# A change to a kernel

A Trainium2 kernel in raw Bass. Each change is traced through the code before it is run; then its result is given, and at the end why.

## The inputs

From the reference program:

~~~python
kernel_name = 'mk_xattn_ffn_d1_seqx_r4_d2e53b'
~~~

The reference program's inputs, by name, type and shape:

~~~text
x: float32 [4, 1024, 256]
ctx_1024: float32 [4, 154, 256]
mask_1x1xSxS2_bk0: bool [1, 1, 1024, 154]
L0_xattn_W_q: float32 [256, 256]
L0_xattn_W_k: float32 [256, 256]
L0_xattn_W_v: float32 [256, 256]
L0_xattn_W_o: float32 [256, 256]
L0_ffn_router_w: float32 [8, 256]
L0_ffn_lora_down: float32 [8, 16, 256]
L0_ffn_lora_up: float32 [8, 256, 16]
~~~

## The kernel

This version passes the check below. Parts that the changes do not touch are left out, as marked.

~~~python
from contextlib import ExitStack
import concourse.bass as bass
from concourse import mybir
F32 = mybir.dt.float32
BF16 = mybir.dt.bfloat16
F16 = mybir.dt.float16
U8 = mybir.dt.uint8
I32 = mybir.dt.int32
ALU = mybir.AluOpType
ACT = mybir.ActivationFunctionType
X = mybir.AxisListType.X
D, H, HD = 256, 16, 16
NB, S, SK = 4, 1024, 154
E, R = 8, 16
P = 128
QB = 512
NJ = QB // P
NBLK = NB * S // QB
KC = D // P
# ... lines 20 to 25 left out
VW = 3 * HD + 1
HG = H // 2
VG = 2 * HG * VW
NT = 10
NK = 2 * NT
HPB = 3
NU = (H + HPB - 1) // HPB
# ... lines 33 to 42 stand in the diff
    def at(self, d):
        return Blk(self.i, self.o + d)
    def row(self):
        return self.i * (2 * QB) + self.o * QB
def build(nc, x, ctxT, mask, maskT, wqT, wkT, wvT, woT, routerT, downT, upT, ident, tri, out):
    with ExitStack() as es:
        def sb(name, shape, dt=F32):
            return es.enter_context(nc.sbuf_tensor(name, shape, dt))
# ... lines 51 to 68 left out
        cin = sb("cin", [P, KC, SK])
# ... lines 70 to 78 left out
        xin = [sb(f"xin{s}", [P, NJ, D]) for s in range(2)]
        xres = [sb(f"xres{s}", [P, NJ, D]) for s in range(2)]
# ... lines 81 to 92 left out
        xnT = sb("xnT", [P, KC, QB])
        qp = sb("qp", [P, 3, 2, QB], BF16)
        qr = sb("qr", [P, 2, QB])
        qst = [sb(f"qst{s}", [NMAX, H, QB], BF16) for s in range(2)]
        negm = sb("negm", [P, NJ, H])
        nms = sb("nms", [P, NJ, H])
# ... lines 99 to 105 stand in the diff
        rden = sb("rden", [P, 2, HG])
        on = sb("on", [P, NJ, D])
        oT = sb("oT", [P, KC, QB])
        x1 = sb("x1", [P, NJ, D])
        x2 = sb("x2", [P, NJ, D])
        z = sb("z", [P, NJ, D])
        x2T = sb("x2T", [P, KC, QB])
        dn = sb("dn", [P, QB])
# ... lines 114 to 122 left out
        ps_t = [psum(f"ps_t{k}") for k in range(2)]
# ... lines 124 to 133 left out
        ctx_in = sem("ctx_in")
        tail_copied = sem("tail_copied")
        x_in = [sem(f"x_in{s}") for s in range(2)]
        xres_in = [sem(f"xres_in{s}") for s in range(2)]
# ... lines 138 to 140 left out
        d_full = [sem(f"d_full{k}") for k in range(2)]
# ... lines 142 to 145 left out
        xn_ready = sem("xn_ready")
# ... lines 147 to 176 left out
        x1_ready = sem("x1_ready")
# ... lines 178 to 187 left out
        def val(b, f):
            if isinstance(b.i, int):
                return f(2 * b.i + b.o)
            at1, at2 = f(2 + b.o), f(4 + b.o)
            return b.i * (at2 - at1) + (2 * at1 - at2)
        def wait(eng, s, v):
            if not isinstance(v, int) or v > 0:
                eng.wait_ge(s, v)
        def hold(eng, s, v):
            wait(eng, s, v)
            eng.sem_inc(passed, 1)
# ... lines 199 to 201 left out
        def plan_kv(b):
            for n, k in (("k0", 0), ("k1", 1), ("v0", 0), ("v1", 1)):
                use(n, 2 * b, k)
        def plan_project(t):
            for n, k in (("xT0", 0), ("xT1", 1), ("q0", 0), ("q1", 1)):
                use(n, t, k)
        def plan_finish(t, part):
# ... lines 209 to 218 left out
            use("up0", t, 1)
            use("up1", t, 0)
        plan_kv(0)
        plan_project(0)
# ... lines 223 to 232 stand in the diff
                plan_finish(t - 1, 1)
            if t + 1 < NBLK:
                use("nmT", t + 1, 1)
        plan_finish(NBLK - 1, 0)
        plan_finish(NBLK - 1, 1)
        ordinal, bank_of, seen = {}, {}, [0, 0]
        for n, t, k in uses:
            seen[k] += 1
            ordinal[n, t] = seen[k]
            bank_of[n] = k
        def nth(b, name):
            return val(b, lambda t: ordinal[name, t])
        def fill(pe, b, name):
            k = bank_of[name]
            wait(pe, d_free[k], val(b, lambda t: ordinal[name, t] - 1))
            return ps_d[k]
        def full(eng, b, name):
            k = bank_of[name]
            eng.wait_ge(d_full[k], nth(b, name))
            return ps_d[k]
        def pb_count(n, on_pool):
            whole, rest = divmod(n, NK)
            mine = [k for k in range(NK) if (k in POOL_TILES) == on_pool]
            return whole * len(mine) + sum(k < rest for k in mine)
        def tile_of(k):
            g, kk = divmod(k, NT)
            return g, kk, kk // 5, kk % 5
        class Slot:
            def __init__(self, b, first, last):
                self.b = b
                self.has_finish = not (first and b.par == 0)
                self.has_project = not last
                self.has_maxima = not (last and b.par == 1)
                self.has_kv = not last and b.par == 0
                self.nxt, self.prj, self.fin = b.at(1), b.at(2), b.at(-1)
# ... lines 268 to 274 left out
                slot(Slot(Blk(NB - 1, s), False, True))
        UNITS = [(kb, j) for kb in range(NU) for j in range(NJ)]
        def units_at(k):
            return UNITS[2 * (k - 6):2 * (k - 6) + 2] if 6 <= k < 18 else []
# ... lines 279 to 298 stand in the diff
                hold(sp, t_full, val(b, lambda t: NK * (t - 2) + NT * (g + 1) if t >= 2 else 0))
                for hh in range(4 * g, 4 * g + 4):
                    for part, slot in ((0, 0), (1, 3), (2, 5)):
                        sp.dma_start(qst[s][16 * slot:16 * slot + 16, 2 * hh:2 * hh + 2, :],
                                     qp[16 * hh:16 * hh + 16, part, :, :]).then_inc(q_heads[s][g], 16)
                hold(sp, q_heads[s][g], val(b, lambda t: 16 * 12 * (t // 2 + 1)))
# ... lines 305 to 308 left out
            def stack_k(b):
                hold(sp, k3_ready, val(b, lambda t: 2 * (t // 2 + 1)))
                sp.dma_start(kdram, kp[:]).then_inc(k_dram, 16)
                hold(sp, s_full, val(b, lambda t: len(UNITS) * t))
                for g in range(2):
                    hold(sp, kst_c_in[g], val(b, lambda t: 16 * (t // 2)))
                hold(sp, k_dram, val(b, lambda t: 16 * (t // 2 + 1)))
# ... lines 316 to 319 left out
            def keys_to_attend(b, g):
                hold(sp, kst_n_in, val(b, lambda t: 16 * 6 * (t // 2 + 1)))
                hold(sp, t_full, val(b, lambda t: NK * (t - 1) + NT * (g + 1) if t else 0))
                sp.dma_start(kst_c[:, HG * g:HG * g + HG, :], kst_n[:, HG * g:HG * g + HG, :]
                             ).then_inc(kst_c_in[g], 16)
                hold(sp, v3_ready, val(b, lambda t: 5 * (t // 2 + 1)))
                hold(sp, o_full, val(b, lambda t: 2 * NJ * (t - 1) + NJ * (g + 1) if t else 0))
                sp.dma_start(v_c[:, g, :], v_n[:, g, :]).then_inc(v_c_in[g], 16)
            def max_rows(b):
                hold(sp, d_free[1], nth(b, "nmT"))
                for part in range(3):
# ... lines 331 to 343 stand in the diff
            for q in range(4):
                sp.dma_start(mtt8[32 * q:32 * q + TAIL, :], maskT[P:SK, :]).then_inc(masks_in, 16)
            sp.wait_ge(dve_cleared, 3)
# ... lines 347 to 355 left out
            sp.dma_start(tri_sb[:], tri).then_inc(late_consts_in, 16)
            for g in range(2):
                stack_q(b0.at(1), g)
# ... lines 359 to 370 stand in the diff
                    keys_to_attend(b.at(1), 0)
                if sl.has_maxima:
                    max_rows(sl.nxt)
                if sl.has_kv:
                    stack_k(b.at(2))
                if sl.has_project:
                    stack_q(sl.prj, 1)
                if b.par == 1 and sl.has_project:
                    keys_to_attend(b.at(1), 1)
# ... lines 380 to 382 left out
        def _(pool):
            order = [("ln1", 0), ("ln1", 1)]
            for t in range(NBLK):
                order += [("ln1", t + 2)] * (t + 2 < NBLK) + [("ln2", t - 1)] * (t > 0)
            order.append(("ln2", NBLK - 1))
            steps_of_norm = 4 * NEWTON + 1
            def scales(b, name, mv, var, rstd, nmr, stats_ready, ready):
                pool.wait_ge(stats_ready, val(b, lambda t: t + 1))
                n = 0
                for _ in range(NEWTON):
                    for what in range(4):
# ... lines 394 to 403 left out
                        hold(pool, pool_step, val(b, lambda t: 1 + steps_of_norm * order.index((name, t)) + n))
                pool.tensor_tensor(nmr[:], mv[:, :, 0], rstd[:], ALU.mult).then_inc(pool_step, 1)
                hold(pool, pool_step, val(b, lambda t: 1 + steps_of_norm * order.index((name, t)) + n + 1))
                pool.tensor_scalar(nmr[:], nmr[:], -1.0, None, ALU.mult).then_inc(ready, 1)
            def scales1(b):
                scales(b, "ln1", mv, var, rstd, nmr, ln1_stats, ln1_scale)
            def scales2(b):
                scales(b, "ln2", mv2, var2, rstd2, nmr2, ln2_stats, ln2_scale)
            def copy_tail(b):
                pool.wait_ge(ctx_in, val(b, lambda t: 16 * (t // 2 + 1)))
                hold(pool, d_full[1], val(b, lambda t: ordinal["v1", t - 2] if t >= 2 else 0))
                for c in range(KC):
                    ins = pool.tensor_copy(ctail[:, c, :, 0:TAIL],
                                           cin[:, c, P:SK].unsqueeze(1).broadcast_to([P, 4, TAIL]))
                ins.then_inc(tail_copied, 1)
            def residual(b, k):
# ... lines 420 to 426 stand in the diff
                if g == 0 and j == 0:
                    wait(pool, d_full[1], val(b, lambda t: ordinal["oT1", t - 1] if t else 0))
                pool.tensor_tensor(on[:, j, P * g:P * g + P].rearrange("p (h d) -> p h d", d=HD),
                                   osum[:, j % 2], rden[:, j % 2].unsqueeze(2).broadcast_to([P, HG, HD]),
                                   ALU.mult).then_inc(on_ready, 1)
            def add_norms(b):
                pool.wait_ge(x2_ready, val(b, lambda t: NJ * (t + 1)))
                wait(pool, y_ready, val(b, lambda t: 2 * t))
# ... lines 435 to 442 left out
            def slot(sl):
                for k in range(NK):
                    if k == 3 and sl.has_project:
# ... lines 446 to 456 stand in the diff
                for j in range(NJ):
                    normalise(sl.b, 1, j)
            run(pool, slot)
            scales2(Blk(NB, -1))
# ... lines 461 to 473 stand in the diff
            def norm1(b):
                act.wait_ge(ln1_scale, val(b, lambda t: t + 1))
                wait(act, d_full[1], val(b, lambda t: ordinal["xT1", t - 1] if t else 0))
                for j in range(NJ):
                    act.activation(xn[:, j, :], xin[b.par][:, j, :], ACT.Identity, bias=nmr[:, j:j + 1],
                                   scale=rstd[:, j:j + 1]).then_inc(xn_ready, 1)
            def norm2(b):
                act.wait_ge(ln2_scale, val(b, lambda t: t + 1))
                wait(act, d_full[1], val(b, lambda t: ordinal["x2T1", t - 1] if t else 0))
                wait(act, z_ready, val(b, lambda t: t))
                for j in range(NJ):
                    act.activation(x2[:, j, :], x1[:, j, :], ACT.Identity, bias=nmr2[:, j:j + 1],
                                   scale=rstd2[:, j:j + 1]).then_inc(x2_ready, 1)
            def xT(b):
                for c in range(KC):
                    src = full(act, b, f"xT{c}")
                    if c == 0:
                        wait(act, d_full[1], val(b, lambda t: ordinal["q1", t - 1] if t else 0))
                    act.copy(xnT[:, c, :], src[:]).then_inc(d_free[c], 1)
            def q1(b):
                for m in range(2):
                    src = full(act, b, f"q{m}")
                    if m == 0:
                        for g in range(2):
                            wait(act, q_heads[(b.par + 1) % 2][g],
                                 val(b, lambda t: 16 * 12 * ((t - 1) // 2 + 1) if t else 0))
                    act.activation(qp[:, 0, m, :], src[:], ACT.Copy, scale=SCALE).then_inc(q1_ready, 1)
            def q2(b):
                for m in range(2):
                    act.wait_ge(qr_ready, val(b, lambda t: 2 * t + m + 1))
                    act.copy(qp[:, 1, m, :], qr[:, m, :]).then_inc(q2_ready, 1)
            def k1(b):
                for m in range(2):
                    src = full(act, b, f"k{m}")
                    if m == 0:
                        wait(act, k_dram, val(b, lambda t: 16 * (t // 2)))
                        if isinstance(b.i, int) and b.i == 0 and b.o == 0:
                            act.wait_ge(pool_cleared, 2)
                    act.copy(kp[:, 0, m, 0:SK], src[:, 0:SK]).then_inc(k1_ready, 1)
            def k2(b):
                for m in range(2):
                    act.wait_ge(kr_ready, val(b, lambda t: 2 * (t // 2) + m + 1))
                    act.copy(kp[:, 1, m, 0:SK], kr[:, m, :]).then_inc(k2_ready, 1)
# ... lines 517 to 519 left out
            def v1(b):
                src = full(act, b, "v0")
                for g in range(2):
                    wait(act, v_c_in[g], val(b, lambda t: 16 * (t // 2)))
# ... lines 524 to 528 left out
                src = full(act, b, "v1")
# ... lines 530 to 538 left out
            def v2(b):
                act.wait_ge(vr_ready, val(b, lambda t: 2 * (t // 2) + 1))
                for g in range(2):
                    ins = act.copy(v_main(1)[:, g], vr[:, 0, P * g:P * g + P].rearrange("p (h d) -> p h d", d=HD))
                ins.then_inc(v2_ready, 1)
                act.wait_ge(vr_ready, val(b, lambda t: 2 * (t // 2) + 2))
                for q in range(4):
                    ins = act.copy(v_tail(q, 1), vt_in(vr[32 * q:32 * q + 32, 1, :], q))
                ins.then_inc(v2_ready, 1)
            def nm_out(b):
                src = full(act, b, "nmT")
                wait(act, nm_rows[(b.par + 1) % 2], val(b, lambda t: 48 * ((t - 1) // 2 + 1) if t else 0))
                act.copy(nmT[:], src[0:3 * H, 0:QB // 2].bitcast(BF16)).then_inc(d_free[1], 1)
            def oT_out(b):
                for c in range(KC):
                    src = full(act, b, f"oT{c}")
                    if c == 0:
                        wait(act, d_full[1], val(b, lambda t: ordinal["wo1", t - 1] if t else 0))
                    act.copy(oT[:, c, :], src[:]).then_inc(d_free[c], 1)
            def x2T_out(b):
                for c in range(KC):
                    src = full(act, b, f"x2T{c}")
                    if c == 0:
                        wait(act, d_full[0], val(b, lambda t: ordinal["down", t - 1] if t else 0))
                    act.copy(x2T[:, c, :], src[:]).then_inc(d_free[c], 1)
            def gate_exp(b):
                act.wait_ge(g_diff, val(b, lambda t: t // 2 + 1))
                act.activation(g_sel[:, 2, :], g_sel[:, 1, :], ACT.Exp).then_inc(g_exp, 1)
            def dn_out(b):
                src = full(act, b, "down")
                act.wait_ge(g_col_ready, val(b, lambda t: t // 2 + 1))
                wait(act, d_full[0], val(b, lambda t: ordinal["up1", t - 1] if t else 0))
                act.activation(dn[:], src[:], ACT.Copy, scale=g_col[:, 0:1]).then_inc(d_free[0], 1)
            def store(b):
                act.wait_ge(y_ready, val(b, lambda t: 2 * (t + 1)))
# ... lines 574 to 579 stand in the diff
            v1(b0)
            v2(b0)
            xT(b0)
            q1(b0)
            q2(b0)
            norm1(b0.at(1))
            xT(b0.at(1))
            q1(b0.at(1))
# ... lines 588 to 624 stand in the diff
            norm2(last)
            x2T_out(last)
            dn_out(last)
            store(last)
        @block.vector
        def _(dve):
            order, done = [], {}
            STEPS = {"ln1": 2 * NJ + 2, "ln2": 2 * NJ + 2, "parts": 4, "gate_a": 8, "gate_b": 3}
            def plan(name, t):
                order.append((name, t))
            plan("ln1", 0)
            plan("ln1", 1)
            plan("parts", 0)
            for t in range(NBLK):
                if t + 2 < NBLK:
                    plan("ln1", t + 2)
                if t > 0:
                    plan("ln2", t - 1)
                    if (t - 1) % 2 == 0:
                        plan("gate_a", t - 1)
                        plan("gate_b", t - 1)
# ... lines 646 to 672 left out
            def ln1(b):
                dve.wait_ge(x_in[b.par], val(b, lambda t: 16 * (t // 2 + 1)))
                wait(dve, xn_ready, val(b, lambda t: NJ * t))
                layer_stats(b, "ln1", xin[b.par], stats, mv, var, rstd, ln1_stats)
            def ln2(b):
                wait(dve, x2_ready, val(b, lambda t: NJ * t))
                dve.wait_ge(x1_ready, val(b, lambda t: 2 * (t + 1)))
                layer_stats(b, "ln2", x1, stats2, mv2, var2, rstd2, ln2_stats)
            def q_rest(b):
                for m in range(2):
                    dve.wait_ge(q1_ready, val(b, lambda t: 2 * t + m + 1))
                    wait(dve, q3_ready, val(b, lambda t: 2 * t))
                    wait(dve, q2_ready, val(b, lambda t: 2 * t))
                    dve.scalar_tensor_tensor(qr[:, m, :], ps_d[m][:], SCALE, qp[:, 0, m, :], ALU.mult,
                                             ALU.subtract).then_inc(qr_ready, 1)
                    dve.wait_ge(qr_ready, val(b, lambda t: 2 * t + m + 1))
                    dve.sem_inc(d_free[m], 1)
            def q3(b):
                for m in range(2):
                    dve.wait_ge(q2_ready, val(b, lambda t: 2 * t + m + 1))
                    dve.tensor_tensor(qp[:, 2, m, :], qr[:, m, :], qp[:, 1, m, :], ALU.subtract
                                      ).then_inc(q3_ready, 1)
            def k_rest(b):
                for m in range(2):
                    dve.wait_ge(k1_ready, val(b, lambda t: 2 * (t // 2) + m + 1))
                    wait(dve, k3_ready, val(b, lambda t: 2 * (t // 2)))
                    dve.tensor_tensor(kr[:, m, :], ps_d[m][:, 0:SK], kp[:, 0, m, 0:SK], ALU.subtract
                                      ).then_inc(kr_ready, 1)
                    dve.wait_ge(kr_ready, val(b, lambda t: 2 * (t // 2) + m + 1))
                    dve.sem_inc(d_free[m], 1)
            def k3(b):
                for m in range(2):
                    dve.wait_ge(k2_ready, val(b, lambda t: 2 * (t // 2) + m + 1))
                    dve.tensor_tensor(kp[:, 2, m, 0:SK], kr[:, m, :], kp[:, 1, m, 0:SK], ALU.subtract
                                      ).then_inc(k3_ready, 1)
# ... lines 708 to 716 left out
            def v_rest(b):
# ... lines 718 to 731 left out
            def v3(b):
                dve.wait_ge(v2_ready, val(b, lambda t: 2 * (t // 2) + 1))
                for g in range(2):
                    ins = dve.tensor_tensor(v_main(g, 2), heads(vr[:, 0, P * g:P * g + P]), v_main(g, 1),
                                            ALU.subtract)
                ins.then_inc(v3_ready, 1)
                dve.wait_ge(v2_ready, val(b, lambda t: 2 * (t // 2) + 2))
                for q in range(4):
                    dve.tensor_tensor(v_tail(q, 2), vt_in(vr[32 * q:32 * q + 32, 1, :], q), v_tail(q, 1),
                                      ALU.subtract).then_inc(v3_ready, 1)
# ... lines 742 to 748 left out
            def max_parts(b):
                dve.wait_ge(s_free, val(b, lambda t: len(UNITS) * (t + 1)))
                wait(dve, d_full[1], val(b, lambda t: ordinal["nmT", t - 1] if t else 0))
                step(dve.tensor_scalar(nms[:], negm[:], SHIFT, None, ALU.add), b, "parts", 1)
                step(dve.tensor_copy(nmp[:, :, 0, :], nms[:]), b, "parts", 2)
                step(dve.tensor_tensor(nmr1[:], nms[:], nmp[:, :, 0, :], ALU.subtract), b, "parts", 3)
                step(dve.tensor_copy(nmp[:, :, 1, :], nmr1[:]), b, "parts", 4)
                dve.tensor_tensor(nmp[:, :, 2, :], nmr1[:], nmp[:, :, 1, :], ALU.subtract).then_inc(nmp_ready, 1)
            def residual(b, k):
                g, kk, _, _ = tile_of(k)
# ... lines 759 to 765 stand in the diff
                wait(dve, on_ready, val(b, lambda t: max(0, 2 * NJ * t + NJ * g + j - 1)))
                o = ps_o[j % 2][:, 0:HG * VW].rearrange("p (h e) -> p h e", e=VW)
                dve.tensor_reduce(osum[:, j % 2], o[:, :, 0:3 * HD].rearrange("p h (x d) -> p h d x", x=3),
                                  X, ALU.add)
                dve.reciprocal(rden[:, j % 2], o[:, :, 3 * HD]).then_inc(o_free, 1)
            def add_x(b, p):
                dve.wait_ge(late_consts_in, 80)
                dve.wait_ge(xres_in[b.par], val(b, lambda t: 16 * (t // 2 + 1)))
                src = full(dve, b, f"wo{p}")
                if p == 0:
                    wait(dve, z_ready, val(b, lambda t: t))
                dve.tensor_tensor(x1[:, 2 * p:2 * p + 2, :], xres[b.par][:, 2 * p:2 * p + 2, :],
                                  src[:].rearrange("p (j d) -> p j d", j=2), ALU.add).then_inc(x1_ready, 1)
                dve.wait_ge(x1_ready, val(b, lambda t: 2 * t + p + 1))
                dve.sem_inc(d_free[p], 1)
            def gate_a(b):
                src = full(dve, b, "logit")
                g = "gate_a"
                step(dve.tensor_copy(g_l[:], src[0:1, 0:E]), b, g, 1)
# ... lines 785 to 795 left out
                dve.tensor_scalar(g_sel[:, 1, :], g_l[:], g_s[:, 0:1], None, ALU.subtract).then_inc(g_diff, 1)
            def gate_b(b):
                g = "gate_b"
                dve.wait_ge(g_exp, val(b, lambda t: t // 2 + 1))
                step(dve.tensor_tensor(g_sel[:, 4, :], g_sel[:, 2, :], g_sel[:, 0, :], ALU.mult), b, g, 1)
                step(dve.tensor_reduce(g_s[:, 1:2], g_sel[:, 4, :], X, ALU.add), b, g, 2)
                step(dve.reciprocal(g_s[:, 2:3], g_s[:, 1:2]), b, g, 3)
                dve.tensor_scalar(g_row[:], g_sel[:, 4, :].unsqueeze(2).broadcast_to([1, E, R]), g_s[:, 2:3], None,
                                  ALU.mult).then_inc(g_row_ready, 1)
            def gate_col(b):
                src = full(dve, b, "gcol")
                wait(dve, d_free[0], val(b, lambda t: ordinal["down", t - 1] if t else 0))
                dve.tensor_copy(g_col[:], src[:, 0:1]).then_inc(g_col_ready, 1)
                dve.wait_ge(g_col_ready, val(b, lambda t: t // 2 + 1))
                dve.sem_inc(d_free[1], 1)
            def add_z(b, p):
                name = f"up{p}"
                src = full(dve, b, name)
                dve.wait_ge(z_ready, val(b, lambda t: t + 1))
                if p == 0:
                    wait(dve, y_out, val(b, lambda t: 16 * t))
                dve.tensor_tensor(y[:, 2 * p:2 * p + 2, :], z[:, 2 * p:2 * p + 2, :],
                                  src[:].rearrange("p (j d) -> p j d", j=2), ALU.add).then_inc(y_ready, 1)
# ... lines 819 to 831 left out
            ln1(b0)
            dve.wait_ge(consts_in, 64)
            dve.tensor_copy(id16[:], id32[:]).then_inc(id16_ready, 1)
            k_rest(b0)
            k3(b0)
            v_rest(b0)
            v3(b0)
            q_rest(b0)
            q3(b0)
            ln1(b0.at(1))
            dve.wait_ge(masks_in, 96)
            for dst, src in ((maskq, m8), (maskk, mt8), (maskt, mtt8)):
                dve.tensor_scalar(dst[:], src[:], -MASKED, MASKED, ALU.mult, ALU.add).then_inc(masks_ready, 1)
            q_rest(b0.at(1))
            q3(b0.at(1))
            for u in range(len(UNITS)):
                maxima(b0, u)
# ... lines 849 to 889 stand in the diff
            last = Blk(NB, -1)
            add_x(last, 0)
            add_x(last, 1)
            ln2(last)
            add_z(last, 0)
            add_z(last, 1)
        @block.tensor
        def _(pe):
            def project_kv(b, v):
                if not v:
                    pe.wait_ge(ctx_in, val(b, lambda t: 16 * (t // 2 + 1)))
                    for m in range(2):
                        dst = fill(pe, b, f"k{m}")
                        for c in range(KC):
                            mm = pe.matmul(dst[:, 0:SK], wk[:, c, P * m:P * m + P], cin[:, c, :],
                                           start=c == 0, stop=c == KC - 1)
                        mm.then_inc(d_full[m], 1)
                    return
                dst = fill(pe, b, "v0")
                for c in range(KC):
                    mm = pe.matmul(dst[:, 0:D], cin[:, c, 0:P], wv[:, c, :], start=c == 0, stop=c == KC - 1)
                mm.then_inc(d_full[0], 1)
                pe.wait_ge(tail_copied, val(b, lambda t: t // 2 + 1))
# ... lines 913 to 916 left out
                mm.then_inc(d_full[1], 1)
            def turn(b, names, src):
                for c, name in enumerate(names):
# ... lines 920 to 922 left out
                    mm.then_inc(d_full[c], 1)
            def project_q(b):
                for c in range(KC):
                    pe.wait_ge(d_free[c], nth(b, f"xT{c}"))
                for m in range(2):
# ... lines 928 to 931 left out
                    mm.then_inc(d_full[m], 1)
            def score_unit(b, u):
# ... lines 934 to 936 left out
                if u == 0:
                    pe.wait_ge(kst_n_in, val(b, lambda t: 16 * 6 * (t // 2 + 1)))
                    pe.wait_ge(q_stack[b.par][0], val(b, lambda t: 48 * (t // 2 + 1)))
                if kb == 2 and j == 0:
                    pe.wait_ge(q_stack[b.par][1], val(b, lambda t: 48 * (t // 2 + 1)))
                wait(pe, s_free, val(b, lambda t: max(0, len(UNITS) * t + u - 1)))
# ... lines 943 to 951 left out
            def score_tile(b, k):
                g, kk, gg, hq = tile_of(k)
                if k == 0:
                    pe.wait_ge(nm_rows[b.par], val(b, lambda t: 48 * (t // 2 + 1)))
                if kk == 0:
                    pe.wait_ge(kst_c_in[g], val(b, lambda t: 16 * (t // 2 + 1)))
                wait(pe, t_done, val(b, lambda t: max(0, NK * t + k - 1)))
# ... lines 959 to 970 left out
            def pv(b, g, j):
                if j == 0:
                    pe.wait_ge(pb_dve, val(b, lambda t: pb_count(NK * t + NT * (g + 1), False)))
                    pe.wait_ge(pb_pool, val(b, lambda t: pb_count(NK * t + NT * (g + 1), True)))
                    pe.wait_ge(v_c_in[g], val(b, lambda t: 16 * (t // 2 + 1)))
                wait(pe, o_free, val(b, lambda t: max(0, 2 * NJ * t + NJ * g + j - 1)))
                dst = ps_o[j % 2]
                first = True
                for half, part in enumerate((pa[g], pb[g])):
                    for kk in range(NT):
                        gg, hq = divmod(kk, 5)
                        if hq < 4:
                            at, w, v = (4 * gg + hq) * VW, VW, (4 * gg + hq) * VW
                        else:
                            at, w, v = 4 * gg * VW, 4 * VW, (HG + 4 * gg) * VW
# ... lines 986 to 989 left out
            def apply_wo(b):
# ... lines 991 to 993 left out
                for p in range(2):
# ... lines 995 to 999 left out
                    mm.then_inc(d_full[p], 1)
# ... lines 1001 to 1003 left out
            def logits(b):
# ... lines 1005 to 1009 left out
                mm.then_inc(d_full[0], 1)
            def gate_col(b):
                pe.wait_ge(one_ready, 1)
                pe.wait_ge(g_row_ready, val(b, lambda t: t // 2 + 1))
                dst = fill(pe, b, "gcol")
                pe.matmul(dst[:, 0:1], g_row[:].rearrange("a e r -> a (e r)"), one1[:], start=True, stop=True
                          ).then_inc(d_full[1], 1)
            def down(b):
# ... lines 1018 to 1022 left out
                mm.then_inc(d_full[0], 1)
            def up(b):
                pe.wait_ge(d_free[0], nth(b, "down"))
                for p in range(2):
# ... lines 1027 to 1031 left out
                    mm.then_inc(d_full[bank_of[name]], 1)
            def project(b):
                pe.wait_ge(xn_ready, val(b, lambda t: NJ * (t + 1)))
                turn(b, ("xT0", "xT1"), xn)
            def max_turn(b):
                dst = fill(pe, b, "nmT")
                hold(pe, nmp_ready, val(b, lambda t: t + 1))
                for j in range(NJ):
                    mm = pe.transpose(dst[0:3 * H, 64 * j:64 * j + 64].bitcast(BF16),
                                      nmp[:, j].rearrange("p a h -> p (a h)"), id16[:])
                mm.then_inc(d_full[1], 1)
            b0 = Blk(0, 0)
            pe.wait_ge(consts_in, 64)
            project_kv(b0, False)
            project_kv(b0, True)
            project(b0)
            project_q(b0)
            project(b0.at(1))
            project_q(b0.at(1))
            pe.wait_ge(id16_ready, 1)
            pe.wait_ge(masks_ready, 3)
            for u in range(len(UNITS)):
                score_unit(b0, u)
            max_turn(b0)
# ... lines 1056 to 1090 stand in the diff
            last = Blk(NB, -1)
            pe.wait_ge(on_ready, 2 * NJ * NBLK)
            turn(last, ("oT0", "oT1"), on)
            apply_wo(last)
# ... lines 1095 to 1097 left out
def kernel(x, ctx_1024, mask_1x1xSxS2_bk0, L0_xattn_W_q, L0_xattn_W_k, L0_xattn_W_v, L0_xattn_W_o,
# ... lines 1099 to 1107 left out
    arrays = {
        "x": laid(np.asarray(x).reshape(NB * S, D)),
        "ctxT": laid(np.asarray(ctx_1024).transpose(0, 2, 1)),
# ... lines 1111 to 1129 left out
~~~

## The check

Each version is built for the chip and then run in the instruction-level simulator with its race detector on. The run must end, and the outputs must be finite and agree with the reference within bounds. A version can fail by a data race, a semaphore race, a deadlock, NaN or inf, wrong values, a read of memory that it has not written, or a refusal by the build. The simulator fills memory that was never written with NaN and refuses most reads of bytes that still belong to an earlier tile.

## Change 1, to the kernel above

~~~diff
--- before.py
+++ after.py
@@ -33,10 +33,11 @@
 MASKED = -float(2 ** 99)
 SHIFT = 9.704060527839234
 EPS = 1e-5
+NRING = 4
 RSQRT_BITS = float(0x5F3759DF)
 NEWTON = 3
 SCALE = 0.25
-POOL_TILES = (2, 5, 8, 12, 15, 18)
+POOL_TILES = (1, 10, 13, 16, 19)
 class Blk:
     def __init__(self, i, o):
         self.i, self.o, self.par = i, o, o % 2
@@ -99,7 +100,7 @@
         nmp = sb("nmp", [P, NJ, 3, H], BF16)
         nmr1 = sb("nmr1", [P, NJ, H])
         nmT = sb("nmT", [3 * H, QB], BF16)
-        p32 = sb("p32", [P, 2, QB])
+        p32 = sb("p32", [P, NRING, QB])
         pa = [sb(f"pa{g}", [P, NT, QB], F16) for g in range(2)]
         pb = [sb(f"pb{g}", [P, NT, QB], F16) for g in range(2)]
         osum = sb("osum", [P, 2, HG, HD])
@@ -223,10 +224,10 @@
         plan_project(1)
         use("nmT", 0, 1)
         for t in range(NBLK):
+            if t > 0:
+                plan_finish(t - 1, 0)
             if t % 2 == 0 and t + 2 < NBLK:
                 plan_kv(t // 2 + 1)
-            if t > 0:
-                plan_finish(t - 1, 0)
             if t + 2 < NBLK:
                 plan_project(t + 2)
             if t > 0:
@@ -279,20 +280,6 @@
         block = es.enter_context(nc.Block())
         @block.sync
         def _(sp):
-            def load_ctx(b):
-                hold(sp, d_full[1], val(b, lambda t: ordinal["v1", t - 2] if t >= 2 else 0))
-                hold(sp, tail_copied, val(b, lambda t: t // 2))
-                bi = b.i + b.o // 2
-                src = ctxT[bi:bi + 1] if isinstance(bi, int) else ctxT[bass.ds(bi, 1)]
-                sp.dma_start(cin[:], src.rearrange("a (c p) k -> p (a c) k", p=P)).then_inc(ctx_in, 16)
-            def load_x(b):
-                hold(sp, xn_ready, val(b, lambda t: NJ * (t - 1)))
-                sp.dma_start(xin[b.par][:], x[bass.ds(b.row(), QB), :].rearrange("(j p) d -> p j d", p=P)
-                             ).then_inc(x_in[b.par], 16)
-            def load_xres(b):
-                hold(sp, x1_ready, val(b, lambda t: 2 * (t - 1)))
-                sp.dma_start(xres[b.par][:], x[bass.ds(b.row(), QB), :].rearrange("(j p) d -> p j d", p=P)
-                             ).then_inc(xres_in[b.par], 16)
             def stack_q(b, g):
                 s = b.par
                 hold(sp, q3_ready, val(b, lambda t: 2 * (t + 1)))
@@ -331,13 +318,10 @@
                     sp.dma_start(qst[b.par][NROW + part:NROW + part + 1, :, :],
                                  nmT[16 * part:16 * part + 16, :]).then_inc(nm_rows[b.par], 16)
             b0 = Blk(0, 0)
-            load_x(b0)
-            load_ctx(b0)
             sp.dma_start(wk[:], wkT.rearrange("(c p) n -> p c n", p=P)).then_inc(consts_in, 16)
             sp.dma_start(id32[:], ident).then_inc(consts_in, 16)
             sp.dma_start(wq[:], wqT.rearrange("(c p) n -> p c n", p=P)).then_inc(consts_in, 16)
             sp.dma_start(wv[:], wvT.rearrange("(c p) n -> p c n", p=P)).then_inc(consts_in, 16)
-            load_x(b0.at(1))
             sp.wait_ge(pool_cleared, 1)
             sp.dma_start(m8[:], mask.rearrange("(j p) k -> p j k", p=P)).then_inc(masks_in, 16)
             sp.dma_start(mt8[:], maskT[0:P, :]).then_inc(masks_in, 16)
@@ -359,12 +343,6 @@
             max_rows(b0)
             def slot(sl):
                 b = sl.b
-                load_xres(b)
-                if sl.has_kv:
-                    load_ctx(b.at(2))
-                if sl.has_project and b.par == 0:
-                    load_x(b.at(2))
-                    load_x(b.at(3))
                 if sl.has_project:
                     stack_q(sl.prj, 0)
                 if b.par == 1 and sl.has_project:
@@ -420,7 +398,7 @@
                 g, kk, _, _ = tile_of(k)
                 pool.wait_ge(t_done, val(b, lambda t: NK * t + k + 1))
                 wait(pool, o_full, val(b, lambda t: 2 * NJ * (t - 1) + NJ * (g + 1) if t else 0))
-                pool.tensor_tensor(pb[g][:, kk, :], p32[:, k % 2, :], pa[g][:, kk, :],
+                pool.tensor_tensor(pb[g][:, kk, :], p32[:, k % NRING, :], pa[g][:, kk, :],
                                    ALU.subtract).then_inc(pb_pool, 1)
             def normalise(b, g, j):
                 pool.wait_ge(o_free, val(b, lambda t: 2 * NJ * t + NJ * g + j + 1))
@@ -446,11 +424,11 @@
                         scales1(sl.prj)
                     if k == 6 and sl.has_finish:
                         scales2(sl.fin)
-                    if k == 1 and sl.has_kv:
+                    if k == 2 and sl.has_kv:
                         copy_tail(sl.b.at(2))
                     if k in POOL_TILES:
                         residual(sl.b, k)
-                    if k == 8 and sl.has_finish:
+                    if k == 10 and sl.has_finish:
                         add_norms(sl.fin)
                     if 12 <= k < 16:
                         normalise(sl.b, 0, k - 12)
@@ -461,13 +439,27 @@
             add_norms(Blk(NB, -1))
         @block.scalar
         def _(act):
+            def load_ctx(b):
+                wait(act, d_full[1], val(b, lambda t: ordinal["v1", t - 2] if t >= 2 else 0))
+                wait(act, tail_copied, val(b, lambda t: t // 2))
+                bi = b.i + b.o // 2
+                src = ctxT[bi:bi + 1] if isinstance(bi, int) else ctxT[bass.ds(bi, 1)]
+                act.dma_start(cin[:], src.rearrange("a (c p) k -> p (a c) k", p=P)).then_inc(ctx_in, 16)
+            def load_x(b):
+                wait(act, xn_ready, val(b, lambda t: NJ * (t - 1)))
+                act.dma_start(xin[b.par][:], x[bass.ds(b.row(), QB), :].rearrange("(j p) d -> p j d", p=P)
+                             ).then_inc(x_in[b.par], 16)
+            def load_xres(b):
+                wait(act, x1_ready, val(b, lambda t: 2 * (t - 1)))
+                act.dma_start(xres[b.par][:], x[bass.ds(b.row(), QB), :].rearrange("(j p) d -> p j d", p=P)
+                             ).then_inc(xres_in[b.par], 16)
             def exps(b, k):
                 g, kk, _, _ = tile_of(k)
                 act.wait_ge(t_full, val(b, lambda t: NK * t + k + 1))
-                engine_has = (k - 2) % NK in POOL_TILES
+                engine_has = (k - NRING) % NK in POOL_TILES
                 wait(act, pb_pool if engine_has else pb_dve,
-                     val(b, lambda t: pb_count(NK * t + k - 1, engine_has) if NK * t + k >= 2 else 0))
-                act.activation(p32[:, k % 2, :], ps_t[k % 2][:], ACT.Exp)
+                     val(b, lambda t: pb_count(NK * t + k - NRING + 1, engine_has) if NK * t + k >= NRING else 0))
+                act.activation(p32[:, k % NRING, :], ps_t[k % 2][:], ACT.Exp)
                 if kk == 0:
                     wait(act, o_full, val(b, lambda t: 2 * NJ * (t - 1) + NJ * (g + 1) if t else 0))
                 act.activation(pa[g][:, kk, :], ps_t[k % 2][:], ACT.Exp).then_inc(t_done, 1)
@@ -574,6 +566,9 @@
                 act.dma_start(out[bass.ds(b.row(), QB), :].rearrange("(j p) d -> p j d", p=P), y[:]
                               ).then_inc(y_out, 16)
             b0 = Blk(0, 0)
+            load_x(b0)
+            load_ctx(b0)
+            load_x(b0.at(1))
             norm1(b0)
             k1(b0)
             k2(b0)
@@ -588,37 +583,46 @@
             q2(b0.at(1))
             nm_out(b0)
             def slot(sl):
+                if sl.has_project and sl.b.par == 0:
+                    load_x(sl.b.at(2))
+                    load_x(sl.b.at(3))
+                if sl.has_kv:
+                    load_ctx(sl.b.at(2))
+                load_xres(sl.b)
                 for k in range(NK):
                     exps(sl.b, k)
-                    if k == 1 and sl.has_kv:
-                        k1(sl.b.at(2))
-                    if k == 2 and sl.has_kv:
-                        k2(sl.b.at(2))
-                        v1(sl.b.at(2))
-                    if k == 3 and sl.has_kv:
-                        v2(sl.b.at(2))
-                    if k == 3 and sl.has_project:
-                        norm1(sl.prj)
-                    if k == 3 and sl.has_finish:
-                        oT_out(sl.fin)
-                    if k == 6 and sl.has_project:
-                        xT(sl.prj)
-                    if k == 7 and sl.has_project:
-                        q1(sl.prj)
-                    if k == 7 and sl.has_finish:
-                        norm2(sl.fin)
-                    if k == 8 and sl.has_project:
-                        q2(sl.prj)
-                    if k == 9 and sl.has_finish:
-                        x2T_out(sl.fin)
-                    if k == 11 and sl.has_finish and sl.fin.par == 0:
-                        gate_exp(sl.fin)
-                    if k == 13 and sl.has_finish:
-                        dn_out(sl.fin)
-                    if k == 16 and sl.has_finish:
-                        store(sl.fin)
-                if sl.has_maxima:
-                    nm_out(sl.nxt)
+                    if sl.has_kv:
+                        if k == 3:
+                            k1(sl.b.at(2))
+                        if k == 4:
+                            k2(sl.b.at(2))
+                            v1(sl.b.at(2))
+                        if k == 5:
+                            v2(sl.b.at(2))
+                    if sl.has_project:
+                        if k == 6:
+                            norm1(sl.prj)
+                        if k == 8:
+                            xT(sl.prj)
+                        if k == 10:
+                            q1(sl.prj)
+                        if k == 11:
+                            q2(sl.prj)
+                    if sl.has_finish:
+                        if k == 1:
+                            oT_out(sl.fin)
+                        if k == 9:
+                            norm2(sl.fin)
+                        if k == 11:
+                            x2T_out(sl.fin)
+                        if k == 14 and sl.fin.par == 0:
+                            gate_exp(sl.fin)
+                        if k == 16:
+                            dn_out(sl.fin)
+                        if k == 19:
+                            store(sl.fin)
+                    if k == 18 and sl.has_maxima:
+                        nm_out(sl.nxt)
             run(act, slot)
             last = Blk(NB, -1)
             oT_out(last)
@@ -759,7 +763,7 @@
                 dve.wait_ge(t_done, val(b, lambda t: NK * t + k + 1))
                 if kk < 2:
                     wait(dve, o_full, val(b, lambda t: 2 * NJ * (t - 1) + NJ * (g + 1) if t else 0))
-                dve.tensor_tensor(pb[g][:, kk, :], p32[:, k % 2, :], pa[g][:, kk, :], ALU.subtract
+                dve.tensor_tensor(pb[g][:, kk, :], p32[:, k % NRING, :], pa[g][:, kk, :], ALU.subtract
                                   ).then_inc(pb_dve, 1)
             def sum_o(b, g, j):
                 dve.wait_ge(o_full, val(b, lambda t: 2 * NJ * t + NJ * g + j + 1))
@@ -849,41 +853,45 @@
             max_parts(b0)
             def slot(sl):
                 for k in range(NK):
-                    if k == 2 and sl.has_project:
-                        ln1(sl.prj)
                     if sl.has_maxima:
                         for kb, j in units_at(k):
                             maxima(sl.nxt, kb * NJ + j)
                     if k not in POOL_TILES:
                         residual(sl.b, k)
-                    if k == 1 and sl.has_kv:
-                        k_rest(sl.b.at(2))
-                    if k == 2 and sl.has_kv:
-                        k3(sl.b.at(2))
-                        v_rest(sl.b.at(2))
-                    if k == 3 and sl.has_kv:
-                        v3(sl.b.at(2))
-                    if k == 5 and sl.has_finish:
-                        add_x(sl.fin, 0)
-                        add_x(sl.fin, 1)
-                        ln2(sl.fin)
-                    if k == 7 and sl.has_project:
-                        q_rest(sl.prj)
-                    if k == 8 and sl.has_project:
-                        q3(sl.prj)
-                    if k == 10 and sl.has_finish and sl.fin.par == 0:
-                        gate_a(sl.fin)
-                    if k == 11 and sl.has_finish and sl.fin.par == 0:
-                        gate_b(sl.fin)
-                    if k == 12 and sl.has_finish and sl.fin.par == 0:
-                        gate_col(sl.fin)
+                    if sl.has_project:
+                        if k == 2:
+                            ln1(sl.prj)
+                        if k == 10:
+                            q_rest(sl.prj)
+                        if k == 11:
+                            q3(sl.prj)
+                    if sl.has_kv:
+                        if k == 3:
+                            k_rest(sl.b.at(2))
+                        if k == 4:
+                            k3(sl.b.at(2))
+                            v_rest(sl.b.at(2))
+                        if k == 5:
+                            v3(sl.b.at(2))
+                    if sl.has_finish:
+                        if k == 3:
+                            add_x(sl.fin, 0)
+                            add_x(sl.fin, 1)
+                            ln2(sl.fin)
+                        if sl.fin.par == 0:
+                            if k == 13:
+                                gate_a(sl.fin)
+                            if k == 14:
+                                gate_b(sl.fin)
+                            if k == 15:
+                                gate_col(sl.fin)
+                        if k == 18:
+                            add_z(sl.fin, 0)
+                            add_z(sl.fin, 1)
                     if 12 <= k < 16:
                         sum_o(sl.b, 0, k - 12)
-                    if k == 15 and sl.has_finish:
-                        add_z(sl.fin, 0)
-                        add_z(sl.fin, 1)
-                if sl.has_maxima:
-                    max_parts(sl.nxt)
+                    if k == 17 and sl.has_maxima:
+                        max_parts(sl.nxt)
                 for j in range(NJ):
                     sum_o(sl.b, 1, j)
             run(dve, slot)
@@ -1056,35 +1064,35 @@
             def slot(sl):
                 for k in range(NK):
                     score_tile(sl.b, k)
-                    if sl.has_kv and k in (1, 2):
-                        project_kv(sl.b.at(2), k == 2)
-                    if sl.has_finish and k == 3:
+                    if sl.has_finish and k == 1:
                         pe.wait_ge(on_ready, val(sl.fin, lambda t: 2 * NJ * (t + 1)))
                         turn(sl.fin, ("oT0", "oT1"), on)
-                    if sl.has_finish and k == 5:
+                    if sl.has_finish and k == 3:
                         apply_wo(sl.fin)
-                    if sl.has_project and k == 6:
+                    if sl.has_kv and k in (3, 4):
+                        project_kv(sl.b.at(2), k == 4)
+                    if sl.has_project and k == 8:
                         project(sl.prj)
-                    if sl.has_project and k == 7:
+                    if sl.has_project and k == 9:
                         project_q(sl.prj)
                     if sl.has_maxima:
                         for kb, j in units_at(k):
                             score_unit(sl.nxt, kb * NJ + j)
                     if sl.has_finish:
-                        if k == 9:
+                        if k == 11:
                             x2_turn(sl.fin)
-                        if k == 10 and sl.fin.par == 0:
+                        if k == 12 and sl.fin.par == 0:
                             logits(sl.fin)
-                        if k == 12:
+                        if k == 15:
                             if sl.fin.par == 0:
                                 gate_col(sl.fin)
                             down(sl.fin)
-                        if k == 14:
+                        if k == 17:
                             up(sl.fin)
+                    if sl.has_maxima and k == 18:
+                        max_turn(sl.nxt)
                     if 12 <= k < 16:
                         pv(sl.b, 0, k - 12)
-                if sl.has_maxima:
-                    max_turn(sl.nxt)
                 for j in range(NJ):
                     pv(sl.b, 1, j)
             run(pe, slot)
~~~

### Trace

1. The diff in order.
- NRING = 4 is added. POOL_TILES becomes (1, 10, 13, 16, 19). p32 grows from 2 to 4 rows of QB.
- In the bank plan, plan_finish(t-1, 0) now precedes plan_kv.
- load_ctx, load_x and load_xres leave the sync queue for the scalar engine, with `wait` in place of `hold` (ctx_in, x_in, xres_in; buffers cin, xin, xres).
- Pool: residual uses k % NRING; copy_tail moves to k=2, add_norms to k=10.
- Scalar: exps uses a ring of 4 and new pb counts; every helper gets a new k; nm_out moves inside the loop at k=18.
- Vector: residual ring; ln1 after the residual; k_rest at 3, k3/v_rest at 4, v3 at 5; add_x and ln2 at 3; q_rest at 10, q3 at 11; gates at 13, 14 and 15; max_parts at 17; add_z at 18.
- Tensor: oT turn at 1, apply_wo then project_kv at 3, v at 4, project at 8, project_q at 9, x2 at 11, logits at 12, gate_col and down at 15, up at 17, max_turn at 18.

2. Does the ring wait name the right tile? exps(b, k) overwrites row k % 4, last used by tile k-4. With t=1, k=0 the predecessor is tile 16 of block 0: (0-4) % 20 = 16, a Pool tile, and pb_count(20-3=17, True) counts indices below 17, which are 1, 10, 13, 16, giving 4. With k=5 the predecessor is tile 1, and pb_count(20t+2, True) includes it. With k=19 it is tile 15 on Vector, and pb_count(20t+16, False) includes 15. Since 20 % 4 = 0, rows agree across blocks. `pb_count(NK * t + k - NRING + 1, engine_has)` closes it.

3. Does Vector still take its o_full wait before the first pb write of each group? The wait stands under `if kk < 2`. In group 0 tile 0 is Vector's. In group 1 tile 10 is Pool's and tile 11 has kk=1. Pool waits on every tile. Covered.

4. Space: p32 gains 2 x 512 x 4 = 4096 bytes per partition. The other allocations are partly left out, so no total can be formed.

5. Are the moved loads safe? load_x(t+3) waits xn_ready >= 4(t+2), which is norm1(t+1), issued by the same engine in slot t-1 (prologue for t=0). load_xres(t) waits x1_ready >= 2(t-1), met by add_x(t-2), in Vector's slot t-1. load_ctx(t+2) waits ordinal["v1", t] and tail_copied t/2+1, both met two slots earlier. The prologue values are zero or negative and are skipped by `if not isinstance(v, int) or v > 0`. The Trainium skill's DMA page allows plain DMAs from the ACT queue, and its increments of 16 are kept. These waits point only backward.

6. Does the bank plan match Tensor's issue order? Tensor issues oT (k=1), wo then k0, k1 (k=3), v (k=4), xT (8), q (9), x2T (11), logit, gcol, down, up, nmT (18). The plan is finish part 0, kv, project, finish part 1, nmT. The contents of part 0 are left out; the names used by turn and apply_wo before kv fit oT0, oT1, wo0, wo1. On that reading the orders agree.

7. Now the consumers must free the banks in that same order. Question: at k=3, where wo and k0 both use ps_d[0], does Vector free wo0 before it waits for something that depends on k0? The case needs has_finish and has_kv together: has_kv is `not last and b.par == 0`, has_finish is `not (first and b.par == 0)`. Slot 0 has no finish and slot 1 has no kv. Slot t=2 has both.

8. Bank 0 ordinals, with part 0 read as in step 6. Prologue: k0, v0, xT0, q0, xT0, q0 are 1 to 6. Slot 0: k0(2), v0(2), xT0(2), q0(2) are 7 to 10. Slot 1: oT0(0), wo0(0), xT0(3), q0(3), x2T0(0), logit(0), down(0), up1(0) are 11 to 18. Slot 2: oT0(1) = 19, wo0(1) = 20, k0(4) = 21.

9. Tensor, slot 2, k=3: apply_wo(1) fills wo0 and wo1, then project_kv(4, False) calls `dst = fill(pe, b, f"k{m}")`, which does `wait(pe, d_free[k], ... ordinal[name, t] - 1)`. It needs d_free[0] >= 20. The twentieth increment is the release of wo0(1), which is `dve.sem_inc(d_free[p], 1)` at the end of add_x(1, 0) on Vector.

10. Vector, slot 2, k=3: after residual(3) the `if sl.has_kv:` block stands first and calls `k_rest(sl.b.at(2))`; `add_x(sl.fin, 0)` stands in the later `if sl.has_finish:` block. k_rest(4), m=0, opens with `dve.wait_ge(k1_ready, ... 2 * (t // 2) + m + 1)`, value 5. Blocks 0 and 2 gave 4 increments. The fifth comes from k1(4) on Scalar.

11. Scalar, slot 2, k=3: k1(4) begins with `src = full(act, b, f"k{m}")`, waiting d_full[0] >= 21, which only Tensor's k0(4) matmul raises, and that is behind the wait of step 9.

12. The cycle: Tensor's k0(4) waits for add_x(1, 0); add_x(1, 0) is queued behind k_rest(4); k_rest(4) waits for k1(4); k1(4) waits for k0(4). Can anything else raise d_free[0] or k1_ready? The printed increments of k1_ready are only in k1, and fills of one bank are serial, so no other consumer can release it in the meantime. Does the reading of part 0 matter? Were wo planned after kv, apply_wo, issued first by Tensor, would wait for releases of k0 not yet filled, and the engines would stop as well. The older code had k_rest at k=1 with kv issued at k=1 and add_x at k=5, so the two never crossed; now they share a k in the wrong order.

13. The remaining waits, briefly. max_turn at k=18 needs up0 released by add_z at Vector's k=18; residual(18) there needs exps(18), which Scalar issues before nm_out, so no cycle. The gate chain goes logits 12, gate_a 13, gate_exp 14, gate_b 14, gate_col 15, down 15, dn_out 16, up 17, add_z 18, store 19: all forward. max_parts at k=17 follows maxima 22 and 23 at k=17, so s_free reaches 24 per block.

14. Weighing: the cycle of step 12 holds on every schedule, since each link is program order or a semaphore. It is met in slot 2, the first slot with both finish and kv. Slots 0 and 1 show no printed race or wrong count. Space remains unformed. The forecast is a hang, with Tensor, Scalar and Vector stopped at k=3 of block 2.

Verdict before the run: it deadlocks (chance of passing: 3 in 100).

### Result

The version deadlocked.

~~~text
DeadlockException: Deadlock detected!
simulate(): machine quiescent with 14 timeline(s) still parked — deadlock:
  Core 0: ACT waits for PE, PE waits for ACT.
  The program has branches, so an instruction said to be still to come may never run.
  Core 0: ACT is stuck at I-1862 (RegisterAlu, just before kernel.py:504): d_full0 (Sem117) is 20 and must be >= 21. PE I-5413 (Matmult, kernel.py:930) adds 1 on each pass of its loop, and PE is stuck in that loop at I-5452; 32 more instructions would add to it.
  Core 0: PE is stuck at I-5452 (Matmult, kernel.py:912): d_free0 (Sem119) is 19 and must be >= 20. ACT I-1843 (TensorCopy, kernel.py:549) adds 1 on each pass of its loop, and ACT is stuck in that loop at I-1862; 32 more instructions would add to it.
  Core 0: DVE is stuck at I-3259 (RegisterAlu, just before kernel.py:703): k1_ready (Sem138) is 4 and must be >= 5. ACT I-1864 (TensorCopy, kernel.py:504) would add 1, but comes 1 instruction after I-1862, where ACT is stuck; 1 more instruction would add to it.
  Core 0: PL is stuck at I-890 (TensorTensor, kernel.py:373): ln2_stats (Sem165) is 1 and must be >= 2. DVE I-3326 (TensorScalarPtr, kernel.py:675) would add 1, but comes 37 instructions after I-3259, where DVE is stuck; 4 more instructions would add to it.
  Core 0: SP is stuck at I-
~~~

## Trying a fix

Steps 9 to 12 found it: PE has `d_free0` 19 of 20, ACT `d_full0` 20 of 21, DVE `k1_ready` 4 of 5. The missing release is DVE's, although the message names ACT's I-1843. Vector must run `add_x` before `k_rest`. The message is cut at SP.

~~~diff
--- before.py
+++ after.py
@@ -866,4 +866,8 @@
                         if k == 11:
                             q3(sl.prj)
+                    if sl.has_finish and k == 3:
+                        add_x(sl.fin, 0)
+                        add_x(sl.fin, 1)
+                        ln2(sl.fin)
                     if sl.has_kv:
                         if k == 3:
@@ -875,8 +879,4 @@
                             v3(sl.b.at(2))
                     if sl.has_finish:
-                        if k == 3:
-                            add_x(sl.fin, 0)
-                            add_x(sl.fin, 1)
-                            ln2(sl.fin)
                         if sl.fin.par == 0:
                             if k == 13:
~~~

At k=3 Vector now frees wo0 and wo1 before it waits for `k1_ready`, so k0(4) can be filled. `ln2` waits only for earlier blocks' `x2_ready`, for `x1_ready`, which `add_x` has just raised, and for Vector's own earlier steps. The order of ln1, ln2, gates and parts is unchanged, so step counts hold, and no space is added. A race in the slots that the hang kept from running remains the main risk; the printed waits show none. Chance of passing: 84 in 100.

The patched version passed the check.

The pass confirms that the cycle is gone and that no second fault shows; the patched version was not run on a chip. The patch cures the fault: both hunks make one move, putting Vector's releases in Tensor's fill order. In slots with both stages `k_rest` now follows `ln2`. The forecast's "waits only" and "step counts hold" rest partly on left-out lines, `layer_stats` among them.

## Why change 1 failed

The rule: each consumer engine frees a bank's fills in the order in which Tensor makes them, since `fill` waits for every earlier release of that bank. It comes from the code. Before the change kv was planned ahead of the finish part, with `k_rest` at k=1 and `add_x` at k=5, so both orders agreed. The skill's PSUM page gives the VectorE and ScalarE queues as strict FIFO, so a chip would hang too (not run).

The trace in hindsight. The forecast before the first run was right. Steps 8 to 12 decided it. Steps 6 and 8 rested on the left-out part of `plan_finish`; the counts in the message agree with that reading. Step 4 could not total the space; this version reached simulation and the patched version passed, so the 4096 bytes fit. The patched version also keeps the ring, the loads and the late slots that steps 2, 5 and 13 closed.

To carry over. When stages of a hand-scheduled pipeline move, and a fill of a PSUM bank waits for all earlier releases of that bank, check that no engine waits for anything that depends on a later fill before it has done its part in releasing an earlier one. Check this in each kind of slot, since the guards decide which stages meet there.
